# A change to a kernel

A Trainium2 kernel in Tile for eight cores. Each change is traced through the code before it is run; then its result is given, and at the end why.

## The reference

~~~python
import numpy as np
import jax
import jax.numpy as jnp
def _softmax(x, axis=-1):
    return jax.nn.softmax(x, axis=axis)
def _gelu(x):
    return jax.nn.gelu(x, approximate=True)
def _silu(x):
    return jax.nn.silu(x)
def _sigmoid(x):
    return jax.nn.sigmoid(x)
def _layernorm(x, axis=-1, eps=1e-05):
    m = jnp.mean(x, axis=axis, keepdims=True)
    v = jnp.var(x, axis=axis, keepdims=True)
    return (x - m) / jnp.sqrt(v + eps)
def _scatter_add(tgt, idx, src, axis=0):
    return tgt.at[idx].add(src)
def _segment_sum(src, seg, n):
    return jax.ops.segment_sum(src, seg, n)
kernel_name = 'mk_macaron_d1_jaxref_r4_16e6c2'
def setup_float32(seed: int=0):
    np.random.seed(seed)
    _w = jnp.asarray
    def _L0_attn_setup():
        import jax, jax.numpy as jnp
        import numpy as np
        B, T, C = (4, 1024, 256)
        H = 16
        LS = 64
        EPS = 1e-06
        def rmsnorm(x, w):
            xf = x.astype(jnp.float32)
            y = xf * jax.lax.rsqrt(jnp.mean(xf * xf, axis=-1, keepdims=True) + EPS)
            return y.astype(x.dtype) * w
        key = jax.random.key(0)
        k1, k2, k3 = jax.random.split(key, 3)
        x = jax.random.normal(k1, (B, T, C), dtype=jnp.float32)
        w_qkv = jax.random.normal(k2, (C, 3 * C), dtype=jnp.float32) * (1.0 / np.sqrt(C))
        ln_w = jnp.ones((C,), dtype=jnp.float32)
        w_proj = jax.random.normal(k3, (C, C), dtype=jnp.float32) * (1.0 / np.sqrt(C))
        return {'x': x, 'w_qkv': w_qkv, 'ln_w': ln_w, 'w_proj': w_proj}
    _L0_attn_in = _L0_attn_setup()
    def _L0_ffn_setup():
        import jax, jax.numpy as jnp
        import numpy as np
        B, S, H = (4, 512, 256)
        E, K = (8, 2)
        I_R, I_S = (4 * H, 8 * H)
        CAP_FACTOR = 1.25
        SCALE = 1.0
        key = jax.random.key(0)
        ks = jax.random.split(key, 9)
        std = 0.02
        return {'x': jax.random.normal(ks[0], (B, S, H), jnp.float32), 'router_w': std * jax.random.normal(ks[1], (E, H), jnp.float32), 'rg': std * jax.random.normal(ks[2], (E, H, I_R), jnp.float32), 'ru': std * jax.random.normal(ks[3], (E, H, I_R), jnp.float32), 'rd': std * jax.random.normal(ks[4], (E, I_R, H), jnp.float32), 'sg': std * jax.random.normal(ks[5], (H, I_S), jnp.float32), 'su': std * jax.random.normal(ks[6], (H, I_S), jnp.float32), 'sd': std * jax.random.normal(ks[7], (I_S, H), jnp.float32)}
    _L0_ffn_in = _L0_ffn_setup()
    _d = {'L0_attn_x': _L0_attn_in['x'], 'L0_attn_w_qkv': _L0_attn_in['w_qkv'], 'L0_attn_ln_w': _L0_attn_in['ln_w'], 'L0_attn_w_proj': _L0_attn_in['w_proj'], 'L0_ffn_router_w': _L0_ffn_in['router_w'], 'L0_ffn_rg': _L0_ffn_in['rg'], 'L0_ffn_ru': _L0_ffn_in['ru'], 'L0_ffn_rd': _L0_ffn_in['rd'], 'L0_ffn_sg': _L0_ffn_in['sg'], 'L0_ffn_su': _L0_ffn_in['su'], 'L0_ffn_sd': _L0_ffn_in['sd']}
    _x0 = _d['L0_attn_x']
    _d['L0_attn_x'] = jax.random.normal(jax.random.fold_in(jax.random.key(0), 1), (2, 2048, 256), dtype=_x0.dtype)
    del _x0
    return _d
def reference_float32(L0_attn_x, L0_attn_w_qkv, L0_attn_ln_w, L0_attn_w_proj, L0_ffn_router_w, L0_ffn_rg, L0_ffn_ru, L0_ffn_rd, L0_ffn_sg, L0_ffn_su, L0_ffn_sd):
    def _L0_attn_ref(x, w_qkv, ln_w, w_proj):
        import jax, jax.numpy as jnp
        import numpy as np
        B, T, C = (4, 1024, 256)
        H = 16
        LS = 64
        EPS = 1e-06
        def rmsnorm(x, w):
            xf = x.astype(jnp.float32)
            y = xf * jax.lax.rsqrt(jnp.mean(xf * xf, axis=-1, keepdims=True) + EPS)
            return y.astype(x.dtype) * w
        Bx, Tx, Cx = x.shape
        ng = Tx // LS
        hd = Cx // H
        xg = x.reshape(Bx, ng, LS, Cx)
        qkv = jnp.einsum('bglc,cd->bgld', xg, w_qkv)
        q, k, v = jnp.split(qkv, 3, axis=-1)
        q = rmsnorm(q, ln_w)
        k = rmsnorm(k, ln_w)
        q = q.reshape(Bx, ng, LS, H, hd).transpose(0, 1, 3, 2, 4)
        k = k.reshape(Bx, ng, LS, H, hd).transpose(0, 1, 3, 2, 4)
        v = v.reshape(Bx, ng, LS, H, hd).transpose(0, 1, 3, 2, 4)
        scale = 1.0 / np.sqrt(hd)
        att = jnp.einsum('bghqd,bghkd->bghqk', q, k) * scale
        causal = jnp.tril(jnp.ones((LS, LS), dtype=bool))
        att = jnp.where(causal, att, -jnp.finfo(att.dtype).max)
        att = jax.nn.softmax(att, axis=-1)
        y = jnp.einsum('bghqk,bghkd->bghqd', att, v)
        y = y.transpose(0, 1, 3, 2, 4).reshape(Bx, Tx, Cx)
        return jnp.einsum('btc,cd->btd', y, w_proj)
    def _L0_ffn_ref(x, router_w, rg, ru, rd, sg, su, sd):
        import jax, jax.numpy as jnp
        import numpy as np
        B, S, H = (4, 512, 256)
        E, K = (8, 2)
        I_R, I_S = (4 * H, 8 * H)
        CAP_FACTOR = 1.25
        SCALE = 1.0
        b, s, h = x.shape
        T = b * s
        capacity = max(int(CAP_FACTOR * T / E), 1)
        xf = x.reshape(T, h)
        eps = jnp.finfo(x.dtype).eps
        xn = xf * jax.lax.rsqrt(jnp.mean(xf * xf, axis=-1, keepdims=True) + eps)
        logits = xn @ router_w.T
        probs = jax.nn.softmax(logits, axis=-1)
        topk_p, topk_i = jax.lax.top_k(probs, K)
        rw = topk_p / jnp.sum(topk_p, axis=-1, keepdims=True)
        one_hot = jax.nn.one_hot(topk_i, E, dtype=x.dtype)
        mask = one_hot.sum(1)
        wdense = (one_hot * rw[..., None]).sum(1)
        sel = mask.T.astype(bool)
        order = jnp.argsort(~sel, axis=1, stable=True)
        dispatch = order[:, :capacity]
        count = sel.sum(axis=1)
        valid = (jnp.arange(capacity)[None, :] < count[:, None]).astype(x.dtype)
        xg = xf[dispatch]
        gate = jax.nn.silu(jnp.einsum('ech,ehi->eci', xg, rg))
        up = jnp.einsum('ech,ehi->eci', xg, ru)
        eout = jnp.einsum('eci,eih->ech', gate * up, rd)
        w = jnp.take_along_axis(wdense.T, dispatch, axis=1)
        contrib = eout * (w * valid)[..., None]
        routed = jnp.zeros_like(xf).at[dispatch.reshape(-1)].add(contrib.reshape(-1, h))
        shared = jax.nn.silu(x @ sg) * (x @ su) @ sd
        return shared + SCALE * routed.reshape(b, s, h)
    x = L0_attn_x
    x = x + 0.5 * _L0_ffn_ref(_layernorm(x, axis=-1), L0_ffn_router_w, L0_ffn_rg, L0_ffn_ru, L0_ffn_rd, L0_ffn_sg, L0_ffn_su, L0_ffn_sd)
    x = x + _L0_attn_ref(_layernorm(x, axis=-1), L0_attn_w_qkv, L0_attn_ln_w, L0_attn_w_proj)
    x = x + 0.5 * _L0_ffn_ref(_layernorm(x, axis=-1), L0_ffn_router_w, L0_ffn_rg, L0_ffn_ru, L0_ffn_rd, L0_ffn_sg, L0_ffn_su, L0_ffn_sd)
    return x
_drawn_inputs = setup_float32
def setup_float32(seed=0):
    import zlib
    import numpy as np
    out = dict(_drawn_inputs(seed))
    spreads = {'L0_attn_ln_w': (1.0, 0.2)}
    factors = {'L0_ffn_router_w': 3.758, 'L0_ffn_rg': 3.293, 'L0_ffn_ru': 3.254, 'L0_ffn_rd': 3.248}
    for name, (base, spread) in spreads.items():
        noise = np.random.default_rng([zlib.crc32(name.encode()), seed]).standard_normal(out[name].shape)
        drawn = base * np.exp(spread * noise) if base else spread * noise
        out[name] = jnp.asarray(drawn.astype(out[name].dtype))
    for name, factor in factors.items():
        out[name] = (out[name] * factor).astype(out[name].dtype)
    return out
def setup_inputs():
    return {k: jnp.asarray(v).astype(jnp.bfloat16) for k, v in setup_float32(0).items()}
def reference(**inputs):
    out = reference_float32(**{k: v.astype(jnp.float32) for k, v in inputs.items()})
    return jax.tree.map(lambda v: v.astype(jnp.bfloat16), out)
~~~

## The kernel

This version passes the check below. Parts that the changes do not touch are left out, as marked.

~~~python
import numpy as np
import ml_dtypes
import concourse.bass as bass
from concourse import mybir
F32 = mybir.dt.float32
BF = mybir.dt.bfloat16
FH = mybir.dt.float16
I32 = mybir.dt.int32
U32 = mybir.dt.uint32
ALU = mybir.AluOpType
ACTF = mybir.ActivationFunctionType
AX = mybir.AxisListType.X
GROUPS = [list(range(8))]
# ... lines 14 to 25 left out
def _constants():
# ... lines 27 to 35 left out
    before = np.zeros((128, 15, 4, 8), np.float32)
# ... lines 37 to 59 left out
    hmask = np.repeat(hm, 64, axis=1)
# ... lines 61 to 78 left out
def kernel(tc, ins, outs):
# ... lines 80 to 87 left out
    with (
        tc.sbuf_pool(name="const", bufs=1) as cp,
        tc.sbuf_pool(name="wts", bufs=1) as wp,
        tc.sbuf_pool(name="per", bufs=1) as pp,
        tc.sbuf_pool(name="work", bufs=2) as wk,
        tc.psum_pool(name="ps", bufs=2) as ps,
    ):
        pid = nc.vector.partition_id()
        xb = pp.tile([128, 4, 256], BF, name="xb")
# ... lines 97 to 99 left out
        cb = cp.tile([128, cb_np.shape[1]], BF, name="cb")
# ... lines 101 to 103 left out
        ch = cp.tile([128, ch_np.shape[1]], FH, name="ch")
# ... lines 105 to 109 left out
        beforec = cb[0:32, 416:896]
        identh = ch[:, 0:128]
        iota0 = ch[:, 128:256]
        rowid = ch[:, 256:288]
        hmaskc = ch[:, 288:800]
        scanm = cf[:, 0:32]
        iota5 = cf[:, 32:37]
        ebase = cf[:, 37:69]
        iota8 = cf[:, 69:77]
        mhalf = cf[:, 77:85]
        onesf = cf[:, 85:213]
        rw = cp.tile([8, 256], BF, name="rw")
        nc.sync.dma_start(out=rw[:], in_=ins["L0_ffn_router_w"][:, :])
        lnw = cp.tile([128, 2], BF, name="lnw")
        nc.scalar.dma_start(out=lnw[:], in_=ins["L0_attn_ln_w"].rearrange("(k p) -> p k", p=128))
        w_sg = wp.tile([128, 2, 2048], BF, name="w_sg")
        w_su = wp.tile([128, 2, 2048], BF, name="w_su")
        w_sd = wp.tile([128, 16, 256], BF, name="w_sd")
        w_rg = wp.tile([128, 2, 1024], BF, name="w_rg")
        w_ru = wp.tile([128, 2, 1024], BF, name="w_ru")
        w_rd = wp.tile([128, 8, 256], BF, name="w_rd")
        w_qkv = wp.tile([128, 2, 768], BF, name="w_qkv")
        w_pr = wp.tile([128, 2, 256], BF, name="w_pr")
        ca = cp.tile([128, ca_np.shape[1]], BF, name="ca")
        causal = ca[:, 0:512]
        basel = ca[0:96, 512:1536].rearrange("p (a c) -> p a c", a=8)
        baser = ca[:, 1536:2048].rearrange("p (t c) -> p t c", t=4)
        sg_v = ins["L0_ffn_sg"].rearrange("(k p) i -> p k i", p=128)
        su_v = ins["L0_ffn_su"].rearrange("(k p) i -> p k i", p=128)
        for c in range(2):
            s = slice(c * 1024, (c + 1) * 1024)
            nc.sync.dma_start(out=w_sg[:, :, s], in_=sg_v[:, :, s])
            nc.sync.dma_start(out=w_su[:, :, s], in_=su_v[:, :, s])
        def hold(w, src):
            nc.gpsimd.tensor_copy(w[(slice(0, 1), 0, slice(0, 1))], src)
        def load_routed(src):
            for w, n in ((w_rg, "rg"), (w_ru, "ru"), (w_rd, "rd")):
                hold(w, src)
                nc.sync.dma_start(out=w[:], in_=ins["L0_ffn_" + n][0].rearrange("(k p) i -> p k i", p=128))
        def load_rest(src):
            hold(w_sd, src)
            nc.sync.dma_start(out=w_sd[:], in_=ins["L0_ffn_sd"].rearrange("(k p) i -> p k i", p=128))
            hold(w_qkv, src)
            nc.sync.dma_start(out=w_qkv[:], in_=ins["L0_attn_w_qkv"].rearrange("(k p) i -> p k i", p=128))
            hold(w_pr, src)
            nc.sync.dma_start(out=w_pr[:], in_=ins["L0_attn_w_proj"].rearrange("(k p) i -> p k i", p=128))
            nc.gpsimd.tensor_copy(ca[0:1, 0:1], src)
            nc.sync.dma_start(out=ca[:], in_=ca_d[:, :])
        rwT = cp.tile([128, 2, 8], BF, name="rwT")
        for k in range(2):
            tp = ps.tile([128, 8], BF, name="tp", tag="tp")
            nc.tensor.transpose(tp[:], rw[:, k * 128 : (k + 1) * 128], ident[0:8, 0:8])
            nc.vector.tensor_copy(rwT[:, k, :], tp[:])
        rsp = ps.tile([128, 8], F32, name="rsp", tag="tp")
        for k in range(2):
            nc.tensor.matmul(rsp[:], ones, rwT[:, k, :], start=k == 0, stop=k == 1)
        rsum = cp.tile([128, 8], F32, name="rsum")
        nc.vector.tensor_copy(rsum[:], rsp[:])
        osel = cp.tile([32, 4], BF, name="osel")
        nc.vector.tensor_copy(osel[:], oselc[:, bass.ds(pid * 4, 4)])
        before = cp.tile([32, 8, 32], BF, name="before")
        nc.vector.tensor_copy(
            before[:].rearrange("p c x -> p (c x)"), beforec[:, bass.ds((7 - pid) * 32, 256)]
        )
        iotaw = cp.tile([128, 128, 8], FH, name="iotaw")
        hmask = cp.tile([128, 2, 8, 64], FH, name="hmask")
        lnq = cp.tile([128, 2], F32, name="lnq")
        vbd = pp.tile([128, 2, 2, 8, 2, 17], FH, name="vbd")
        def late_setup():
            nc.gpsimd.tensor_copy(iotaw[:], iota0.unsqueeze(2).broadcast_to((128, 128, 8)))
            nc.gpsimd.memset(vbd[:], 0.0)
            nc.gpsimd.memset(vbd[0:64, :, :, :, 0, 16:17], 1.0)
            nc.gpsimd.memset(vbd[64:128, :, :, :, 1, 16:17], 1.0)
            nc.vector.tensor_tensor(lnq[:], lnw[:], lnw[:], ALU.mult)
            nc.vector.tensor_scalar(lnq[:], lnq[:], 0.25, None, ALU.mult)
            for k in range(2):
                nc.vector.tensor_scalar(
                    hmask[:, k].rearrange("p h c -> p (h c)"), hmaskc, lnq[:, k : k + 1], None, ALU.mult
                )
        def powm(out_ap, in_ap, n):
            nc.gpsimd.tensor_tensor(out_ap, in_ap, mhalf[:, 0:n], ALU.pow)
        def ln_stats(xt, mv, tiles):
            for t in tiles:
                st = wk.tile([128, 6], F32, name="st", tag="st", bufs=4)
                nc.vector.bn_stats(st[:], xt[:, t, :])
                nc.vector.bn_aggr(mv[:, t, :], st[:])
        def ln_rstd(mv, rstd, t0, n):
            ve = wk.tile([128, n], F32, name="ve", tag="ve%d" % n, bufs=4)
            nc.vector.tensor_scalar(ve[:], mv[:, t0 : t0 + n, 1], EPS_LN, None, ALU.add)
            powm(rstd[:, t0 : t0 + n], ve[:], n)
        def ln_apply(xt, xln, mv, rstd, t):
            nc.vector.tensor_scalar(
                xln, xt[:, t, :], mv[:, t, 0:1], rstd[:, t : t + 1], ALU.subtract, ALU.mult
            )
        def transposed(xln, xlnT, t):
            tp = ps.tile([128, 2, 128], FH, name="tp", tag="tp")
            for k in range(2):
                nc.tensor.transpose(tp[:, k, :], xln[:, t, k * 128 : (k + 1) * 128], identh)
            nc.scalar.copy(xlnT[:, :, t * 128 : (t + 1) * 128], tp[:])
        def glu(w_g, w_u, k_it, rhsT, n, hT):
            for it in range(k_it):
                s = slice(it * 128, (it + 1) * 128)
                g = ps.tile([128, 512], F32, name="g", tag="gu", bufs=4)
                u = ps.tile([128, 512], F32, name="u", tag="gu", bufs=4)
                for k in range(2):
                    nc.tensor.matmul(g[:, :n], w_g[:, k, s], rhsT[:, k, :n], start=k == 0, stop=k == 1)
                for k in range(2):
                    nc.tensor.matmul(u[:, :n], w_u[:, k, s], rhsT[:, k, :n], start=k == 0, stop=k == 1)
                a = wk.tile([128, 512], F32, name="a", tag="silu", bufs=4)
                nc.scalar.activation(a[:, :n], g[:, :n], ACTF.Silu)
                nc.vector.tensor_tensor(hT[:, it, :n], u[:, :n], a[:, :n], ALU.mult)
        def ffn(layer, xt, xln, xlnT, mv, rstd, xraw=None):
            L = str(layer)
            rows = nc.dram_tensor("rows" + L, (128, 8, 1024), FH)
            eo = nc.dram_tensor("eo" + L, (8, 128, 1280), BF)
            with tc.collective(
                replica_groups=GROUPS, shared_outs=[rows[:, :, :]], sems=1, stream="rows"
            ) as cc:
                inc = cc.remote_dma_broadcast_einops(
                    rows[:, :, :],
                    xln[:].rearrange("p t c -> p (t c)"),
                    remote_sem=cc.sems[0],
                    repeat="R p f -> S p R f",
                )
                cc.wait_inc(cc.sems[0], inc, acquire=[rows[:, :, :]])
            with tc.high_priority():
                lp = ps.tile([128, 4, 8], F32, name="lp", tag="tp")
                for t in range(4):
                    ts = slice(t * 128, (t + 1) * 128)
                    for k in range(2):
                        src = xlnT if xraw is None else xraw
                        nc.tensor.matmul(lp[:, t, :], src[:, k, ts], rwT[:, k, :], start=k == 0, stop=k == 1)
                b48 = (128, 4, 8)
                lg = wk.tile([128, 4, 8], F32, name="lg")
                if xraw is None:
                    nc.vector.tensor_copy(lg[:], lp[:])
                else:
                    mw = wk.tile([128, 4, 8], F32, name="mw")
                    nc.vector.tensor_tensor(
                        mw[:], mv[:, :, 0:1].broadcast_to(b48), rsum[:].unsqueeze(1).broadcast_to(b48), ALU.mult
                    )
                    nc.vector.tensor_tensor(lg[:], lp[:], mw[:], ALU.subtract)
                mx = pp.tile([128, 4, 8], F32, name="mx", tag="mx")
                mi = wk.tile([128, 4, 8], U32, name="mi")
                for t in range(4):
                    nc.vector.max(mx[:, t, :], lg[:, t, :])
                    nc.vector.max_index(mi[:, t, :], mx[:, t, :], lg[:, t, :])
                is01 = pp.tile([128, 2, 4, 8], F32, name="is01", tag="is01")
                b248 = (128, 2, 4, 8)
                nc.vector.tensor_tensor(
                    is01[:],
                    iota8.unsqueeze(1).unsqueeze(2).broadcast_to(b248),
                    mi[:, :, 0:2].rearrange("p t s -> p s t").unsqueeze(3).broadcast_to(b248),
                    ALU.is_equal,
                )
                sel = wk.tile([128, 4, 8], BF, name="sel")
                nc.vector.tensor_tensor(sel[:], is01[:, 0], is01[:, 1], ALU.add)
                sT = ps.tile([32, 128], F32, name="sT", tag="tp")
                nc.tensor.matmul(sT[:], sel[:].rearrange("p t e -> p (t e)"), ident, start=True, stop=True)
                selT = pp.tile([32, 128], BF, name="selT", tag="selT")
                nc.vector.tensor_copy(selT[:], sT[:])
                selA = pp.tile([32, 8, 128], BF, name="selA", tag="selA")
                with tc.collective(replica_groups=GROUPS, shared_outs=[selA[:]], sems=1, stream="sel") as cc:
                    inc = cc.remote_dma_broadcast_einops(
                        selA[:], selT[:], remote_sem=cc.sems[0], repeat="R p f -> S p R f"
                    )
                    cc.wait_inc(cc.sems[0], inc, acquire=[selA[:]])
                if layer == 0:
                    load_routed(selA[0:1, 7, 0:1])
                op = ps.tile([128, 8, 4], F32, name="op", tag="tp")
                for c in range(8):
                    nc.tensor.matmul(op[:, c, :], selA[:, c, :], osel[:], start=True, stop=True)
                own = wk.tile([128, 32], BF, name="own")
                nc.vector.tensor_copy(own[:], op[:].rearrange("p c t -> p (c t)"))
                pp2 = ps.tile([128, 2, 32], F32, name="pp2", tag="tp")
                nc.tensor.matmul(pp2[:, 0, :], ones, own[:], start=True, stop=True)
                nc.tensor.matmul(pp2[:, 1, :], tri2, own[:], start=True, stop=True)
                scn = wk.tile([128, 32], F32, name="scn")
                nc.vector.tensor_tensor_scan(scn[:], scanm, pp2[:, 0, :], 0.0, ALU.mult, ALU.add)
                val = wk.tile([128, 32], I32, name="val")
                nc.vector.scalar_tensor_tensor(val[:], scn[:], 4095.0, pp2[:, 1, :], ALU.add, ALU.add)
                lo_i = wk.tile([128, 32], I32, name="lo_i")
                nc.vector.tensor_scalar(lo_i[:], val[:], 127, None, ALU.bitwise_and)
                lo = wk.tile([128, 32], FH, name="lo")
# ... lines 294 to 296 left out
                hoh = wk.tile([128, 5, 32], FH, name="hoh")
# ... lines 298 to 304 left out
                rh = wk.tile([128, 5, 32], FH, name="rh")
                nc.vector.tensor_tensor(rh[:], hoh[:], rowid.unsqueeze(1).broadcast_to(b532), ALU.mult)
                lp2 = ps.tile([128, 5], F32, name="lp2", tag="tp")
                for jb in range(4):
                    oh = wk.tile([128, 128, 8], FH, name="oh", tag="oh", bufs=2)
# ... lines 310 to 318 left out
                lst = wk.tile([128, 5], I32, name="lst")
                nc.vector.tensor_scalar(lst[:], lp2[:], 2048.0, None, ALU.add)
                xg = wk.tile([128, 5, 256], FH, name="xg")
                rows_v = rows[:, :, :].rearrange("p c (t f) -> (p c t) f", t=4)
                for i in range(5):
                    nc.gpsimd.indirect_dma_start(
                        out=xg[:, i, :],
                        out_offset=None,
                        in_=rows_v,
                        in_offset=bass.IndirectOffsetOnAxis(ap=lst[:, i : i + 1], axis=0),
                    )
                if layer == 0:
                    load_rest(xg[0:1, 4, 0:1])
            hS = pp.tile([128, 16, 512], BF, name="hS", tag="hS")
            glu(w_sg, w_su, 16, xlnT, 512, hS)
            ms = wk.tile([128, 4], F32, name="ms")
            nc.vector.tensor_tensor(ms[:], rstd[:], rstd[:], ALU.mult)
            nc.vector.tensor_tensor(ms[:], ms[:], mv[:, :, 1], ALU.mult)
            nc.vector.tensor_scalar(ms[:], ms[:], EPS_MOE, None, ALU.add)
            r2 = wk.tile([128, 4], F32, name="r2")
            powm(r2[:], ms[:], 4)
            if xraw is not None:
                nc.vector.tensor_tensor(r2[:], r2[:], rstd[:], ALU.mult)
            dd = wk.tile([128, 4], F32, name="dd")
            nc.vector.tensor_tensor(dd[:], mx[:, :, 0], mx[:, :, 1], ALU.subtract)
            nc.vector.tensor_tensor(dd[:], dd[:], r2[:], ALU.mult)
            th = wk.tile([128, 4], F32, name="th")
            nc.scalar.activation(th[:], dd[:], ACTF.Tanh, scale=0.5)
            hw = wk.tile([128, 2, 4], F32, name="hw")
            nc.vector.tensor_scalar(hw[:, 0], th[:], 0.25, 0.25, ALU.mult, ALU.add)
            nc.vector.tensor_scalar(hw[:, 1], th[:], -0.25, 0.25, ALU.mult, ALU.add)
            cap = ps.tile([32, 128], F32, name="cap", tag="tp")
            for c in range(8):
                nc.tensor.matmul(cap[:], before[:, c, :], selA[:, c, :], start=c == 0, stop=c == 7)
            car = wk.tile([32, 1], F32, name="car")
            nc.vector.tensor_reduce(car[:], cap[:], AX, ALU.add)
            posT = wk.tile([32, 128], F32, name="posT")
            nc.vector.tensor_tensor_scan(posT[:], onesf[0:32, :], selT[:], car[:], ALU.mult, ALU.add)
            posh = wk.tile([32, 128], FH, name="posh")
            nc.vector.tensor_scalar(posh[:], posT[:], -1.0, 1000.0, ALU.add, ALU.min)
            pt2 = ps.tile([128, 32], FH, name="pt2", tag="tp")
            nc.tensor.transpose(pt2[:], posh[:], identh[0:32, 0:32])
            po = wk.tile([128, 32], I32, name="po")
            nc.vector.tensor_copy(po[:], pt2[:])
            hio = wk.tile([128, 32], I32, name="hio")
            nc.vector.tensor_scalar(hio[:], po[:], 7, None, ALU.arith_shift_right)
            r1 = wk.tile([128, 32], F32, name="r1")
            nc.vector.scalar_tensor_tensor(r1[:], hio[:], -639.0, ebase, ALU.mult, ALU.add)
            ro = wk.tile([128, 4, 8], F32, name="ro")
            nc.vector.scalar_tensor_tensor(
                ro[:].rearrange("p t e -> p (t e)"), po[:], 5.0, r1[:], ALU.mult, ALU.add
            )
            va = wk.tile([128, 4, 8], F32, name="va")
            nc.vector.tensor_scalar(va[:].rearrange("p t e -> p (t e)"), po[:], 640.0, None, ALU.is_lt)
            va2 = wk.tile([128, 2, 4, 8], F32, name="va2")
            nc.vector.tensor_tensor(va2[:], is01[:], va[:].unsqueeze(1).broadcast_to(b248), ALU.mult)
            rr = wk.tile([128, 2, 4, 8], F32, name="rr")
            nc.vector.tensor_tensor(rr[:], va2[:], ro[:].unsqueeze(1).broadcast_to(b248), ALU.mult)
            idxf = wk.tile([128, 2, 4], F32, name="idxf")
            nc.vector.tensor_reduce(idxf[:], rr[:], AX, ALU.add)
            idx = wk.tile([128, 2, 4], I32, name="idx")
            nc.vector.tensor_copy(idx[:], idxf[:])
            vs = wk.tile([128, 2, 4], F32, name="vs")
            nc.vector.tensor_reduce(vs[:], va2[:], AX, ALU.add)
            wv = wk.tile([128, 2, 4], F32, name="wv")
            nc.vector.tensor_tensor(wv[:], hw[:], vs[:], ALU.mult)
            eos = pp.tile([128, 5, 256], BF, name="eos", tag="eos")
            for ch_, (i0, ni) in enumerate(((0, 3), (3, 2))):
                n = ni * 128
                xgT = wk.tile([128, 2, 384], FH, name="xgT", tag="xgT")
                tp = ps.tile([128, 2, 384], FH, name="tp", tag="tp")
                for i in range(ni):
                    for k in range(2):
                        nc.tensor.transpose(
                            tp[:, k, i * 128 : (i + 1) * 128], xg[:, i0 + i, k * 128 : (k + 1) * 128], identh
                        )
                nc.vector.tensor_copy(xgT[:, :, :n], tp[:, :, :n])
                hR = wk.tile([128, 8, 384], BF, name="hR", tag="hR")
                glu(w_rg, w_ru, 8, xgT, n, hR)
                for i in range(ni):
                    ep = ps.tile([128, 256], F32, name="ep", tag="acc")
                    for k in range(8):
                        nc.tensor.matmul(
                            ep[:], hR[:, k, i * 128 : (i + 1) * 128], w_rd[:, k, :], start=k == 0, stop=k == 7
                        )
                    nc.scalar.copy(eos[:, i0 + i, :], ep[:])
                fs = slice(i0 * 256, (i0 + ni) * 256)
                with tc.collective(
                    replica_groups=GROUPS, shared_outs=[eo[:, :, fs]], sems=1, stream="eo"
                ) as cc:
                    inc = cc.remote_dma_broadcast_einops(
                        eo[:, :, fs],
                        eos[:, i0 : i0 + ni, :].rearrange("p i f -> p (i f)"),
                        remote_sem=cc.sems[0],
                        repeat="R p f -> S R p f",
                    )
                    cc.wait_inc(cc.sems[0], inc, acquire=[eo[:, :, fs]])
            xs = pp.tile([128, 4, 256], F32, name="xs", tag="xs")
            for t in range(4):
                dp = ps.tile([128, 256], F32, name="dp", tag="acc")
                for k in range(16):
                    nc.tensor.matmul(
                        dp[:], hS[:, k, t * 128 : (t + 1) * 128], w_sd[:, k, :], start=k == 0, stop=k == 15
                    )
                nc.vector.scalar_tensor_tensor(xs[:, t, :], dp[:], 0.5, xt[:, t, :], ALU.mult, ALU.add)
            eo_v = eo[:, :, :].rearrange("e p (i f) -> (e p i) f", f=256)
            def combine(t, xnew):
                yg = wk.tile([128, 2, 256], BF, name="yg", tag="yg", bufs=4)
                for s in range(2):
                    nc.gpsimd.indirect_dma_start(
                        out=yg[:, s, :],
                        out_offset=None,
                        in_=eo_v,
                        in_offset=bass.IndirectOffsetOnAxis(ap=idx[:, s, t : t + 1], axis=0),
                    )
                yield
                nc.vector.scalar_tensor_tensor(
                    xs[:, t, :], yg[:, 0, :], wv[:, 0, t : t + 1], xs[:, t, :], ALU.mult, ALU.add
                )
                nc.vector.scalar_tensor_tensor(
                    xnew[:, t, :], yg[:, 1, :], wv[:, 1, t : t + 1], xs[:, t, :], ALU.mult, ALU.add
# ... lines 440 to 446 stand in the diff
            ln_apply(xt, xl[:, 0, :], mv, rstd, t)
# ... lines 448 to 454 stand in the diff
            )
            yield
# ... lines 457 to 470 stand in the diff
                for k in range(2):
                    nc.tensor.matmul(
                        vp[:, g, :],
                        xT[:, k, g * 128 : (g + 1) * 128],
                        w_qkv[:, k, 512:768],
                        start=k == 0,
                        stop=k == 1,
                    )
            vb = t % 2
            vv = vp[:].rearrange("p g (a h d) -> p (g a) h d", h=2, d=16)
            for hp in range(2):
                r = slice(64 * hp, 64 * hp + 64)
                nc.scalar.copy(
                    vbd[r, vb, :, :, hp, 0:16].rearrange("p g a d -> p (g a) d"), vv[r, :, hp, :]
                )
            yield
            qkn = wk.tile([128, 512], FH, name="qkn", bufs=3)
            nc.vector.tensor_scalar(qkn[:, 0:256], qk[:, 0:256], rqk[:, 0:1], None, ALU.mult)
            nc.scalar.activation(qkn[:, 256:512], qk[:, 256:512], ACTF.Copy, scale=rqk[:, 1:2])
# ... lines 490 to 496 stand in the diff
            for k in range(2):
                nc.vector.tensor_tensor(
                    kbd[:, k],
                    qkT[:, 2 + k, :].rearrange("p (g c) -> p g c", g=2).unsqueeze(2).broadcast_to((128, 2, 8, 64)),
# ... lines 501 to 507 stand in the diff
                for g in range(2):
                    nc.tensor.matmul(
                        S[64 * g : 64 * g + 64, :],
                        qkT[:, k, 64 * g : 64 * g + 64],
                        kbd[:, k, g].rearrange("p h c -> p (h c)"),
                        start=False,
                        stop=True,
                        skip_group_check=True,
                    )
                nc.vector.tensor_reduce(
# ... lines 518 to 524 stand in the diff
            nc.tensor.matmul(
                nt[64:96, :], nmb[:].rearrange("p a h -> p (a h)"), ident, start=True, stop=True
            )
            nc.scalar.copy(baser[64:96, t, :], nt[64:96, :])
            PT = wk.tile([128, 8, 128], FH, name="PT", bufs=3)
            for k in range(2):
                ST = ps.tile([128, 4, 128], F32, name="ST", tag="gu", bufs=4)
                for a in range(4):
                    for g in range(2):
                        nc.tensor.matmul(
                            ST[:, a, 64 * g : 64 * g + 64],
                            kbd[:, k, g, 2 * a : 2 * a + 2, :].rearrange("p h c -> p (h c)"),
                            qkT[:, k, 64 * g : 64 * g + 64],
                            start=a == 0 and g == 0,
                            stop=False,
                            skip_group_check=True,
                        )
                for a in range(4):
                    nc.tensor.matmul(
                        ST[:, a, :], basel[:, 4 * k + a, :], baser[0:96, t, :], start=False, stop=True,
                        skip_group_check=True,
                    )
                nc.scalar.activation(PT[:, 4 * k : 4 * k + 4, :], ST[:], ACTF.Exp)
            yield
            yp = ps.tile([128, 8, 34], F32, name="yp", tag="acc")
            for a in range(8):
                for g in range(2):
                    nc.tensor.matmul(
                        yp[64 * g : 64 * g + 64, a, :],
                        PT[:, a, 64 * g : 64 * g + 64],
                        vbd[:, vb, g, a].rearrange("p h d -> p (h d)"),
                        start=True,
# ... lines 557 to 565 stand in the diff
            yield
            ty = ps.tile([128, 2, 128], FH, name="ty", tag="tp")
# ... lines 568 to 574 stand in the diff
                nc.tensor.matmul(op[:], yT[:, k, :], w_pr[:, k, :], start=k == 0, stop=k == 1)
            nc.vector.tensor_tensor(xnew[:, t, :], op[:], xt[:, t, :], ALU.add)
            yield
        def pipeline(gens, skew):
            live = [True] * len(gens)
            step = 0
            while any(live):
                for i, g in enumerate(gens):
                    if live[i] and step >= i * skew:
                        try:
                            next(g)
                        except StopIteration:
                            live[i] = False
                step += 1
        x1 = pp.tile([128, 4, 256], F32, name="x1")
        x2 = pp.tile([128, 4, 256], F32, name="x2")
        x3 = pp.tile([128, 4, 256], BF, name="x3")
        xln = [pp.tile([128, 4, 256], FH, name="xln%d" % i) for i in range(2)]
        xlnT = [pp.tile([128, 2, 512], FH, name="xlnT%d" % i) for i in range(2)]
        mv = [pp.tile([128, 4, 2], F32, name="mv%d" % i) for i in range(3)]
        rstd = [pp.tile([128, 4], F32, name="rstd%d" % i) for i in range(3)]
        xraw = pp.tile([128, 2, 512], BF, name="xraw")
        for t in range(4):
            tp = ps.tile([128, 2, 128], BF, name="tp", tag="tp")
            for k in range(2):
                nc.tensor.transpose(tp[:, k, :], xb[:, t, k * 128 : (k + 1) * 128], ident)
            nc.scalar.copy(xraw[:, :, t * 128 : (t + 1) * 128], tp[:])
        ln_stats(xb, mv[0], range(4))
        ln_rstd(mv[0], rstd[0], 0, 4)
        for t in range(4):
            ln_apply(xb, xln[0][:, t, :], mv[0], rstd[0], t)
        for t in range(4):
            transposed(xln[0], xlnT[0], t)
        late_setup()
        combine0 = ffn(0, xb, xln[0], xlnT[0], mv[0], rstd[0], xraw)
        def middle(t):
            yield from combine0(t, x1)
            yield from attention(t, x1, x2, mv[1], rstd[1])
            ln_stats(x2, mv[2], [t])
            ln_rstd(mv[2], rstd[2], t, 1)
# ... lines 615 to 621 stand in the diff
        def last(t):
            yield from combine1(t, x3)
            with tc.collective(replica_groups=GROUPS, shared_outs=[every[:, t]], sems=1, stream="out") as cc:
                inc = cc.remote_dma_broadcast_einops(
                    every[:, t], x3[:, t, :], remote_sem=cc.sems[0], repeat="R p f -> S p R f"
                )
                cc.wait_inc(cc.sems[0], inc, acquire=[every[:, t]])
            yield
            nc.sync.dma_start(out=ov[:, t], in_=every[:, t])
        pipeline([last(t) for t in range(4)], 1)
~~~

## The check

Each version is built for the chip and then run in the instruction-level simulator with its race detector on. The run must end, and the outputs must be finite and agree with the reference within bounds. A version can fail by a data race, a semaphore race, a deadlock, NaN or inf, wrong values, a read of memory that it has not written, or a refusal by the build. The simulator fills memory that was never written with NaN and refuses most reads of bytes that still belong to an earlier tile. Tile gives a tile its slot at its first write; tiles of one tag take their slots in the order in which the code first writes them, while other ready work may be reordered; a deadlock over slots is found when the kernel is built.

## Change 1, to the kernel above

~~~diff
--- before.py
+++ after.py
@@ -440,7 +440,7 @@
                 )
             return combine
         def attention(t, xt, xnew, mv, rstd):
-            xl = wk.tile([128, 1, 256], FH, name="xl", bufs=3)
+            xl = wk.tile([128, 1, 256], FH, name="xl", bufs=4)
             ln_stats(xt, mv, [t])
             ln_rstd(mv, rstd, t, 1)
             yield
@@ -448,7 +448,7 @@
             tp = ps.tile([128, 2, 128], FH, name="tp", tag="tp")
             for k in range(2):
                 nc.tensor.transpose(tp[:, k, :], xl[:, 0, k * 128 : (k + 1) * 128], identh)
-            xT = wk.tile([128, 2, 256], FH, name="xT", bufs=3)
+            xT = wk.tile([128, 2, 256], FH, name="xT", bufs=4)
             nc.scalar.copy(
                 xT[:].rearrange("p k (g r c) -> p (k g) r c", g=2, r=2),
                 tp[:].rearrange("p k (g c) -> p (k g) c", g=2).unsqueeze(2).broadcast_to((128, 4, 2, 64)),
@@ -457,14 +457,14 @@
             qk = ps.tile([128, 512], F32, name="qk", tag="gu", bufs=4)
             for k in range(2):
                 nc.tensor.matmul(qk[:], xT[:, k, 64:192], w_qkv[:, k, 0:512], start=k == 0, stop=k == 1)
-            ssq = wk.tile([128, 2], F32, name="ssq", bufs=3)
-            sqj = wk.tile([128, 256], BF, name="sqj", bufs=3)
+            ssq = wk.tile([128, 2], F32, name="ssq", bufs=4)
+            sqj = wk.tile([128, 256], BF, name="sqj", bufs=4)
             for i in range(2):
                 nc.scalar.activation(
                     sqj[:], qk[:, i * 256 : (i + 1) * 256], ACTF.Square, accum_out=ssq[:, i : i + 1]
                 )
             nc.vector.tensor_scalar(ssq[:], ssq[:], 1.0 / 256, EPS_ATT, ALU.mult, ALU.add)
-            rqk = wk.tile([128, 2], F32, name="rqk", bufs=3)
+            rqk = wk.tile([128, 2], F32, name="rqk", bufs=4)
             powm(rqk[:], ssq[:], 2)
             vp = ps.tile([128, 2, 256], F32, name="vp", tag="acc")
             for g in range(2):
@@ -490,7 +490,7 @@
             tq = ps.tile([128, 4, 128], FH, name="tq", tag="tp")
             for i in range(4):
                 nc.tensor.transpose(tq[:, i, :], qkn[:, i * 128 : (i + 1) * 128], identh)
-            qkT = wk.tile([128, 4, 128], FH, name="qkT", bufs=3)
+            qkT = wk.tile([128, 4, 128], FH, name="qkT", bufs=4)
             nc.scalar.copy(qkT[:], tq[:])
             yield
             kbd = wk.tile([128, 2, 2, 8, 64], FH, name="kbd", bufs=3)
@@ -501,7 +501,7 @@
                     hmask[:, k].unsqueeze(1).broadcast_to((128, 2, 8, 64)),
                     ALU.mult,
                 )
-            nm = wk.tile([128, 16], F32, name="nm", bufs=3)
+            nm = wk.tile([128, 16], F32, name="nm", bufs=4)
             for k in range(2):
                 S = ps.tile([128, 512], F32, name="S", tag="gu", bufs=4)
                 nc.tensor.matmul(S[:], ident, causal, start=True, stop=False, skip_group_check=True)
@@ -518,7 +518,7 @@
                     nm[:, 8 * k : 8 * k + 8], S[:].rearrange("p (h c) -> p h c", c=64), AX, ALU.max, negate=True
                 )
             yield
-            nmb = wk.tile([128, 2, 16], BF, name="nmb", bufs=3)
+            nmb = wk.tile([128, 2, 16], BF, name="nmb", bufs=4)
             nc.vector.tensor_copy(nmb[:, 0, :], nm[:])
             nc.vector.tensor_tensor(nmb[:, 1, :], nm[:], nmb[:, 0, :], ALU.subtract)
             nt = ps.tile([128, 128], F32, name="nt", tag="tp")
@@ -557,9 +557,9 @@
                         stop=True,
                     )
             ypv = yp[:].rearrange("p a (h d) -> p (a h) d", h=2)
-            rec = wk.tile([128, 16], F32, name="rec", bufs=3)
+            rec = wk.tile([128, 16], F32, name="rec", bufs=4)
             nc.vector.reciprocal(rec[:], ypv[:, :, 16])
-            y = wk.tile([128, 16, 16], FH, name="y", bufs=3)
+            y = wk.tile([128, 16, 16], FH, name="y", bufs=4)
             nc.vector.tensor_tensor(
                 y[:], ypv[:, :, 0:16], rec[:].unsqueeze(2).broadcast_to((128, 16, 16)), ALU.mult
             )
@@ -568,7 +568,7 @@
             yf = y[:].rearrange("p h d -> p (h d)")
             for k in range(2):
                 nc.tensor.transpose(ty[:, k, :], yf[:, k * 128 : (k + 1) * 128], identh)
-            yT = wk.tile([128, 2, 128], FH, name="yT", bufs=3)
+            yT = wk.tile([128, 2, 128], FH, name="yT", bufs=4)
             nc.scalar.copy(yT[:], ty[:])
             op = ps.tile([128, 256], F32, name="op", tag="acc")
             for k in range(2):
@@ -615,7 +615,7 @@
             yield
             ln_apply(x2, xln[1][:, t, :], mv[2], rstd[2], t)
             transposed(xln[1], xlnT[1], t)
-        pipeline([middle(t) for t in range(4)], 2)
+        pipeline([middle(t) for t in range(4)], 1)
         combine1 = ffn(1, x2, xln[1], xlnT[1], mv[2], rstd[2])
         every = pp.tile([128, 4, 8, 256], BF, name="every")
         ov = out.rearrange("b s c -> (b s) c").rearrange("(r t p) c -> p t r c", r=8, p=128)
~~~

### Trace

1. The diff, hunk by hunk.
 - Hunks 1 and 2: `xl` and `xT`, SBUF pool `wk`, from 3 to 4 slots.
 - Hunk 3: `ssq`, `sqj`, `rqk` to 4 slots.
 - Hunk 4: `qkT` to 4. `kbd` is printed as context, still 3.
 - Hunk 5: `nm` to 4.
 - Hunk 6: `nmb` to 4.
 - Hunk 7: `rec`, `y` to 4.
 - Hunk 8: `yT` to 4.
 - Hunk 9: `pipeline([middle(t) ...], 2)` becomes skew 1. It touches the code order of everything in `combine0`, `attention` and the tail of `middle`, including PSUM tags `gu`, `acc`, `tp` and the persistent tile `vbd`.

2. Space. Growth per partition: xl 512, xT 1024, ssq 8, sqj 512, rqk 8, qkT 1024, nm 64, nmb 64, rec 64, y 512, yT 512 bytes. That is about 4.2 KiB before padding. The total cannot be formed because lines are left out. No dtype, shape or operand changes, so no new legality question arises.

3. The segments of `middle(t)`, cut at each `yield`.
 - Seg 0: the two gathers of `combine`.
 - Seg 1: the rest of `combine`, then `ln_stats` and `ln_rstd`.
 - Seg 2: `ln_apply`, transposes, `xT`.
 - Seg 3: `qk`, `ssq`, `rqk`, `vp`, and the copy into `vbd`.
 - Seg 4: `qkn`, `tq`, `qkT`.
 - Seg 5: `kbd`, `S`, `nm`.
 - Seg 6: `nmb`, `nt`, `ST`, `PT`.
 - Seg 7: `yp`, `rec`, `y`.
 - Seg 8: `ty`, `yT`, `op`, `xnew`.
 - Seg 9: layer-norm statistics of `x2`.
 - Seg 10: `ln_apply`, `transposed`.
 `pipeline` runs generator i when `step >= i * skew`, in ascending i within a step. Generator i therefore emits seg (step − i·skew).

4. Do the SBUF tiles left at 3 slots survive the shorter skew? `kbd` is written in seg 5 and last read by the `ST` matmuls in seg 6. At step 6, t0 reads kbd0 before t1 writes kbd1; at step 7, t1 reads kbd1 before t2 writes kbd2. At most one or two are open, and 3 slots hold them. `PT` is written in seg 6 and read in seg 7, giving the same count. `qkn` is written and read inside seg 4. The tiles raised to 4 slots have one slot per t, so they cannot block at all. This closes.

5. PSUM tag `gu`, 4 slots: `qk` is allocated in seg 3 and still read in seg 4 by `nc.vector.tensor_scalar(qkn[:, 0:256], qk[:, 0:256], ...)`. Do too many others come between? With skew 1:
 - Step 3: qk0.
 - Step 4: t0 reads qk0, then qk1.
 - Step 5: t0 makes two `S`, t1 reads qk1, then qk2.
 - Step 6: t0 makes two `ST`, t1 makes two `S`, then t2 reads qk2, then qk3.
 Between qk2's first write and its last read come four `gu` tiles, so five tiles pass through four slots. A strict rotation would hand the fourth of them qk2's slot, whose reader comes later in the code.
 The allocator, however, takes slots from a free pool. The two `ST` tiles are released by `nc.scalar.activation(PT..., ST[:], ACTF.Exp)`, which needs nothing from t2, so the second `S` of t1 can take a freed `ST` slot. Step 7 has the same shape with qk3. At no point must more than four be open together. No cycle follows under a free pool; this stays a minor doubt.

6. Tag `acc`, 2 slots: `vp` is filled and copied out within seg 3, `yp` is consumed in seg 7, `op` in seg 8. Each closes before the code moves on. Tag `tp` likewise: `tp`, `tq`, `nt`, `ty` are each evacuated within their own segment. The default slots hold.

7. `vbd` is no rotating tile. It is `vbd = pp.tile([128, 2, 2, 8, 2, 17], FH, name="vbd")`, with two halves chosen by hand through `vb = t % 2`. The write is in seg 3: `vbd[r, vb, :, :, hp, 0:16]` from `vp`. The read is in seg 7: the `yp` matmuls take `vbd[:, vb, g, a]`. The distance is four segments. Do two halves still suffice?

8. Old skew 2, run by hand. t0 writes half 0 at step 3 and reads it at step 7. t2 starts at step 4 and writes half 0 at step 4 + 3 = 7. Within step 7 generator 0 runs first, so the read precedes the overwrite in code order. t1 writes half 1 at step 5 and reads at 9; t3 writes at 6 + 3 = 9, after it. The old order has no room to spare.

9. New skew 1, run by hand.
 - t0 writes half 0 at step 3 and reads at step 7.
 - t1 writes half 1 at step 4 and reads at step 8.
 - t2 writes half 0 at step 5 and reads at step 9.
 - t3 writes half 1 at step 6 and reads at step 10.
 At step 5, t2's `nc.scalar.copy` replaces columns 0:16 of all of half 0, both head parities and both g. t0's `yp` matmuls come two steps later, so they read the values of tile 2. At step 8, t1 reads the values of tile 3.

10. Could dependency tracking restore the intended value? Tile orders conflicting accesses to one tile as the code writes them. The step-5 write comes after the step-3 write, and the step-7 read comes after both, so the read is ordered behind the step-5 copy. Everything is synchronised, so no race is reported, but the value is the wrong one. The bytes are written and belong to `vbd`, so no uninitialised or stale-slot read is flagged. The ones column at index 16 is set in `late_setup` for both halves and not rewritten, so `rec` stays a correct finite reciprocal.

11. Size of the error. For t = 0 and 1, `y` is the right softmax weights applied to another 128 tokens' v rows. Since v is a projection of layer-normed x, the projected attention is unrelated to the intended one. It enters `x2` directly through `nc.vector.tensor_tensor(xnew[:, t, :], op[:], xt[:, t, :], ALU.add)`. Half of each core's tokens are affected by order-one amounts, far beyond bf16 rounding.

12. The remaining effect of the skew: `ln_stats` and `ve` use 4 slots and are consumed locally; `yg` has 4 slots for four tiles; `mv`, `rstd`, `x1`, `x2` and `baser[:, t, :]` are indexed by t, so they do not alias.

13. Weighing. The `vbd` overwrite follows from the code order on every schedule and gives finite wrong numbers. A rival is a build-time slot deadlock on `gu`, which would need strict rotation rather than a free pool. The forecast is that the kernel builds, runs to the end without a race, and disagrees with the reference.

Verdict before the run: it gives wrong values (chance of passing: 3 in 100).

### Result

The version gave wrong values.

~~~text
AssertionError: relative error 3.585131e-01 > 2e-2
assert 0.3585130531578066 < 0.02
~~~

## Trying a fix

Step 9 of the trace found this fault: relative error 3.585131e-01 against 2e-2 comes from `vbd[r, vb, ...]` with `vb = t % 2`. At skew 1, with the copy in seg 3 and the `yp` matmuls in seg 7, a repair must supply four `vbd` copies; three fail, as t3 writes at step 6 and t0 reads at step 7.

~~~diff
--- before.py
+++ after.py
@@ -175,5 +175,5 @@
         hmask = cp.tile([128, 2, 8, 64], FH, name="hmask")
         lnq = cp.tile([128, 2], F32, name="lnq")
-        vbd = pp.tile([128, 2, 2, 8, 2, 17], FH, name="vbd")
+        vbd = pp.tile([128, 4, 2, 8, 2, 17], FH, name="vbd")
         def late_setup():
             nc.gpsimd.tensor_copy(iotaw[:], iota0.unsqueeze(2).broadcast_to((128, 128, 8)))
@@ -477,5 +477,5 @@
                         stop=k == 1,
                     )
-            vb = t % 2
+            vb = t
             vv = vp[:].rearrange("p g (a h d) -> p (g a) h d", h=2, d=16)
             for hp in range(2):
~~~

Each t now owns a copy, so no later `vp` copy can replace values that a `yp` matmul still needs. The `memset` calls slice the whole copy axis, so zeros and ones reach all four. `vbd` grows by 2176 bytes per partition; the SBUF total rests on left-out lines. The failing version built and ran to its end with the same PSUM order, so a slot deadlock is unlikely. A second wrong value hidden behind the first is the smaller risk. Chance of passing: 92 in 100.

The patched version passed the check.

The pass confirms the cause: the two patched lines give each t its own part of `vbd`, at skew 1 and with all the new `bufs` kept. The patch cures the fault, adds no order and gives up only 2176 bytes per partition. Four parts are what skew 1 needs while the copy stays in seg 3 and the `yp` matmuls in seg 7; they are not the only possible repair, since skew 2 kept two parts right. The space total rested on left-out lines; the build now settles that it fits. No other hand-picked half shows in the printed lines; the patched version was not run on a chip.

## Why change 1 failed

Tile keeps the written order of conflicting accesses to one tile, so a value read after a later write in code order is wrong yet synchronised. Before the change `pipeline(..., 2)` put t=2's write in the same step as t=0's read, and `pipeline` runs lower generators first; that order alone protected the two halves. A chip (not run) would compute the same wrong values in the failing version, since the program order itself is wrong.

The trace in hindsight. The forecast was right. Steps 7 to 9 decided it, and step 10 explains rightly why the failure shows as values and not as a race. Their steps and slot counts hold when recounted.

Step 5 left a doubt about tag `gu` and rested partly on how the allocator hands out slots. The failing and the patched version both built and ran to a comparison, which settles it for these builds. Step 2 could not form the space total; the builds settle that too. Step 11's size was an estimate, which the message bears out.

To carry over. When a software pipeline's skew is shortened, list every buffer rotated by a hand-written index such as `t % 2`, and compare its number of parts with the write-to-last-read distance in steps divided by the new skew. The parts must be at least that many, unless every item has its own; an equal number is enough here only because `pipeline` runs the earlier generator first within a step. Adding `bufs` to pool tiles does nothing for it.
